# Four-layer conditional residual kernel: rebalanced input queues, tensor-engine warm-up, and expert copies split between Vector and Scalar engines with four output banks

A Trainium2 kernel in raw Bass, reviewed for correctness before it was run.

## The reference

~~~python
import numpy as np
import jax
import jax.numpy as jnp
def _softmax(x, axis=-1):
    return jax.nn.softmax(x, axis=axis)
def _gelu(x):
    return jax.nn.gelu(x, approximate=True)
def _silu(x):
    return jax.nn.silu(x)
def _sigmoid(x):
    return jax.nn.sigmoid(x)
def _layernorm(x, axis=-1, eps=1e-05):
    m = jnp.mean(x, axis=axis, keepdims=True)
    v = jnp.var(x, axis=axis, keepdims=True)
    return (x - m) / jnp.sqrt(v + eps)
def _scatter_add(tgt, idx, src, axis=0):
    return tgt.at[idx].add(src)
def _segment_sum(src, seg, n):
    return jax.ops.segment_sum(src, seg, n)
kernel_name = 'mk_cond_resid_d4_seqx_r8_b2f14b'
def setup_inputs(seed: int=0):
    np.random.seed(seed)
    _w = jnp.asarray
    def _rec_inputs():
        import jax
        import jax.numpy as jnp
        _rk = jax.random.key(seed)
        x = -7.109e-05 + 0.9999 * jax.random.normal(jax.random.fold_in(_rk, 1), (32, 32, 256), jnp.float32)
        _lenS = 32 - jax.random.randint(jax.random.fold_in(_rk, 7), (32,), 0, max(1, 32 // 4) + 1, jnp.int32)
        _lenS2 = 32 - jax.random.randint(jax.random.fold_in(_rk, 8), (32,), 0, max(1, 32 // 4) + 1, jnp.int32)
        itok_B_1_198 = jax.random.randint(jax.random.fold_in(_rk, 11), (32,), 1, 199, jnp.int32)
        itok_B_0_3 = jax.random.randint(jax.random.fold_in(_rk, 12), (32,), 0, 4, jnp.int32)
        itok_B_0_6 = jax.random.randint(jax.random.fold_in(_rk, 13), (32,), 0, 7, jnp.int32)
        itok_B_0_15 = jax.random.randint(jax.random.fold_in(_rk, 14), (32,), 0, 16, jnp.int32)
        return (x, itok_B_1_198, itok_B_0_3, itok_B_0_6, itok_B_0_15)
    x, itok_B_1_198, itok_B_0_3, itok_B_0_6, itok_B_0_15 = _rec_inputs()
    def _L0_cond_setup():
        import jax, jax.numpy as jnp
        import numpy as np
        B, C, T = (128, 32, 256)
        S, D = (200, 32)
        key = jax.random.key(seed)
        k1, k2, k3 = jax.random.split(key, 3)
        x = jax.random.normal(k1, (B, C, T), dtype=jnp.float32)
        conditions = jax.random.randint(k2, (B,), 0, S, dtype=jnp.int64)
        weights = jax.random.normal(k3, (S, C, D), dtype=jnp.float32) / jnp.sqrt(jnp.float32(C))
        return {'x': x, 'conditions': conditions, 'weights': weights}
    _L0_cond_all = _L0_cond_setup()
    _L0_cond_in = {k: v for k, v in _L0_cond_all.items() if k in ('weights',)}
    del _L0_cond_all
    def _L1_cond_setup():
        import jax, jax.numpy as jnp
        import numpy as np
        B, S, D_IN, D_OUT, R, E = (8, 256, 256, 256, 16, 4)
        key = jax.random.key(seed)
        ks = jax.random.split(key, 7)
        x = jax.random.normal(ks[0], (B, S, D_IN), dtype=jnp.float32)
        W_base = jax.random.normal(ks[1], (D_OUT, D_IN), dtype=jnp.float32) * 0.02
        Wt = jax.random.normal(ks[2], (D_IN, D_IN), dtype=jnp.float32) * 0.02
        A = jax.random.normal(ks[3], (E, R, D_IN), dtype=jnp.float32) * 0.02
        B_w = jax.random.normal(ks[4], (E, D_OUT, R), dtype=jnp.float32) * 0.02
        Wp = jax.random.normal(ks[5], (D_OUT, D_OUT), dtype=jnp.float32) * 0.02
        scaling = jnp.ones((E,), dtype=jnp.float32)
        adapter_idx = jax.random.randint(ks[6], (B,), 0, E)
        return {'x': x, 'W_base': W_base, 'Wt': Wt, 'A': A, 'B_w': B_w, 'Wp': Wp, 'scaling': scaling, 'adapter_idx': adapter_idx}
    _L1_cond_all = _L1_cond_setup()
    _L1_cond_in = {k: v for k, v in _L1_cond_all.items() if k in ('W_base', 'Wt', 'A', 'B_w', 'Wp', 'scaling')}
    del _L1_cond_all
    def _L2_cond_setup():
        import jax, jax.numpy as jnp
        import numpy as np
        B, T, D_IN, D_OUT = (16, 256, 256, 256)
        N_ADAPTERS, RANK = (8, 16)
        key = jax.random.key(seed)
        k_x, k_w, k_a, k_b, k_s, k_idx = jax.random.split(key, 6)
        x = jax.random.normal(k_x, (B, T, D_IN), dtype=jnp.float32)
        W = jax.random.normal(k_w, (D_OUT, D_IN), dtype=jnp.float32) * (1.0 / np.sqrt(D_IN))
        A = jax.random.normal(k_a, (N_ADAPTERS, RANK, D_IN), dtype=jnp.float32) * 0.02
        Bm = jax.random.normal(k_b, (N_ADAPTERS, D_OUT, RANK), dtype=jnp.float32) * 0.02
        scalings = jnp.ones((N_ADAPTERS,), dtype=jnp.float32)
        adapter_idx = jax.random.randint(k_idx, (B,), 0, N_ADAPTERS, dtype=jnp.int32)
        return {'x': x, 'W': W, 'A': A, 'Bm': Bm, 'scalings': scalings, 'adapter_idx': adapter_idx}
    _L2_cond_all = _L2_cond_setup()
    _L2_cond_in = {k: v for k, v in _L2_cond_all.items() if k in ('W', 'A', 'Bm', 'scalings')}
    del _L2_cond_all
    def _L3_cond_setup():
        import jax, jax.numpy as jnp
        import numpy as np
        key = jax.random.key(seed)
        k1, k2, k3, k4 = jax.random.split(key, 4)
        B, S, IN, OUT, E = (64, 32, 256, 256, 16)
        bound = 1.0 / np.sqrt(IN)
        x = jax.random.normal(k1, (B, S, IN), dtype=jnp.float32)
        idx = jax.random.randint(k2, (B,), 0, E, dtype=jnp.int64)
        W = jax.random.uniform(k3, (E, IN, OUT), dtype=jnp.float32, minval=-bound, maxval=bound)
        b = jnp.full((E, OUT), 0.1, dtype=jnp.float32)
        return {'x': x, 'id': idx, 'W': W, 'b': b}
    _L3_cond_all = _L3_cond_setup()
    _L3_cond_in = {k: v for k, v in _L3_cond_all.items() if k in ('W', 'b')}
    del _L3_cond_all
    return {'x': x, 'itok_B_1_198': itok_B_1_198, 'itok_B_0_3': itok_B_0_3, 'itok_B_0_6': itok_B_0_6, 'itok_B_0_15': itok_B_0_15, 'L0_cond_weights': _L0_cond_in['weights'], 'L1_cond_W_base': _L1_cond_in['W_base'], 'L1_cond_Wt': _L1_cond_in['Wt'], 'L1_cond_A': _L1_cond_in['A'], 'L1_cond_B_w': _L1_cond_in['B_w'], 'L1_cond_Wp': _L1_cond_in['Wp'], 'L1_cond_scaling': _L1_cond_in['scaling'], 'L2_cond_W': _L2_cond_in['W'], 'L2_cond_A': _L2_cond_in['A'], 'L2_cond_Bm': _L2_cond_in['Bm'], 'L2_cond_scalings': _L2_cond_in['scalings'], 'L3_cond_W': _L3_cond_in['W'], 'L3_cond_b': _L3_cond_in['b']}
def reference(x, itok_B_1_198, itok_B_0_3, itok_B_0_6, itok_B_0_15, L0_cond_weights, L1_cond_W_base, L1_cond_Wt, L1_cond_A, L1_cond_B_w, L1_cond_Wp, L1_cond_scaling, L2_cond_W, L2_cond_A, L2_cond_Bm, L2_cond_scalings, L3_cond_W, L3_cond_b):
    import jax
    import jax.numpy as jnp
    def _L0_cond_ref(x, conditions, weights):
        import jax, jax.numpy as jnp
        import numpy as np
        B, C, T = (128, 32, 256)
        S, D = (200, 32)
        w = weights[conditions]
        return jnp.einsum('bct,bcd->bdt', x, w)
    def _L1_cond_ref(x, W_base, Wt, A, B_w, Wp, scaling, adapter_idx):
        import jax, jax.numpy as jnp
        import numpy as np
        B, S, D_IN, D_OUT, R, E = (8, 256, 256, 256, 16, 4)
        base = jnp.einsum('bsi,oi->bso', x, W_base)
        h = jnp.einsum('bsi,ji->bsj', x, Wt)
        Ab = A[adapter_idx]
        Bb = B_w[adapter_idx]
        sc = scaling[adapter_idx]
        z = jnp.einsum('bsj,brj->bsr', h, Ab)
        l = jnp.einsum('bsr,bor->bso', z, Bb)
        lora_out = jnp.einsum('bso,po->bsp', l, Wp) * sc[:, None, None]
        return base + lora_out
    def _L2_cond_ref(x, W, A, Bm, scalings, adapter_idx):
        import jax, jax.numpy as jnp
        import numpy as np
        B, T, D_IN, D_OUT = (16, 256, 256, 256)
        N_ADAPTERS, RANK = (8, 16)
        H = jnp.einsum('btd,od->bto', x, W)
        A_b = A[adapter_idx]
        B_b = Bm[adapter_idx]
        s_b = scalings[adapter_idx]
        xa = jnp.einsum('btd,brd->btr', x, A_b)
        delta = jnp.einsum('btr,bor->bto', xa, B_b)
        delta = jax.lax.stop_gradient(delta * s_b[:, None, None])
        return H + delta
    def _L3_cond_ref(x, id, W, b):
        import jax, jax.numpy as jnp
        import numpy as np
        Wg = W[id]
        bg = b[id]
        out = jnp.einsum('bsi,bio->bso', x, Wg) + bg[:, None, :]
        return out
    x = x + _L0_cond_ref(x, itok_B_1_198, L0_cond_weights)
    x = x + _L1_cond_ref(x, L1_cond_W_base, L1_cond_Wt, L1_cond_A, L1_cond_B_w, L1_cond_Wp, L1_cond_scaling, itok_B_0_3)
    x = x + _L2_cond_ref(x, L2_cond_W, L2_cond_A, L2_cond_Bm, L2_cond_scalings, itok_B_0_6)
    x = x + _L3_cond_ref(x, itok_B_0_15, L3_cond_W, L3_cond_b)
    return x
_drawn_inputs = setup_inputs
def setup_inputs(seed=0):
    import zlib
    import numpy as np
    out = dict(_drawn_inputs(seed))
    spreads = {'L1_cond_scaling': (1.0, 0.6),
     'L2_cond_scalings': (1.0, 0.6),
     'L3_cond_b': (0.10000000149011612, 0.6)}
    factors = {'L1_cond_Wt': 8.0,
     'L1_cond_A': 8.0,
     'L1_cond_B_w': 8.0,
     'L1_cond_Wp': 8.0,
     'L2_cond_A': 3.424,
     'L2_cond_Bm': 3.43}
    for name, (base, spread) in spreads.items():
        noise = np.random.default_rng([zlib.crc32(name.encode()), seed]).standard_normal(out[name].shape)
        drawn = base * np.exp(spread * noise) if base else spread * noise
        out[name] = jnp.asarray(drawn.astype(out[name].dtype))
    for name, factor in factors.items():
        out[name] = (out[name] * factor).astype(out[name].dtype)
    return out
~~~

## The kernel before

This version passed the check below.

~~~python
from contextlib import ExitStack
import concourse.bass as bass
from concourse import mybir
P = 128
F32 = mybir.dt.float32
I32 = mybir.dt.int32
U32 = mybir.dt.uint32
ALU = mybir.AluOpType
ACT = mybir.ActivationFunctionType
B, C, D = 32, 32, 256
KT = D // P
ROWS = B * C
BG = P // C
G = B // BG
NE1, NE2, NE3, RANK = 4, 8, 16, 16
R1, R2 = NE1 * RANK, NE2 * RANK
RG = BG * RANK
H = P // 2
PAIRS = G // 2
N0 = 200
LOADS3 = 8
EL = NE3 // LOADS3
def cond_resid_kernel(nc, xT, wt, wpT, wb, b2p2, ab, q2, small, ids, w0, w3, b3, out):
    with ExitStack() as ctx:
        def sb(name, shape, dt=F32):
            return ctx.enter_context(nc.sbuf_tensor(name, shape, dt))
        def sem(name):
            return ctx.enter_context(nc.semaphore(name))
        xT_sb = sb("xT_sb", [P, KT, ROWS])
        wt_sb = sb("wt_sb", [P, KT, D])
        wpT_sb = sb("wpT_sb", [P, KT, D])
        b1T_sb = sb("b1T_sb", [P, KT, D])
        b2p2_sb = sb("b2p2_sb", [P, KT, D + R2])
        ab_sb = sb("ab_sb", [P, KT, 2 * R1])
        small_sb = sb("small_sb", [P, 1 + NE2 + 2 + BG])
        ids_sb = sb("ids_sb", [P, 4 * B + PAIRS + G], I32)
        chosen = sb("chosen", [1, 3, B], I32)
        ident = sb("ident", [P, P])
        q2_row = sb("q2_row", [P, PAIRS], I32)
        q2_pair = sb("q2_pair", [P, PAIRS, D])
        w0_bd = sb("w0_bd", [P, G, BG, C])
        bias = sb("bias", [P, G, D])
        mask1 = sb("mask1", [P, PAIRS, 2, BG])
        p1 = sb("p1", [P, KT, R1])
        q1T = sb("q1T", [P, KT, R1])
        b12 = sb("b12", [P, KT, D])
        p2_all = sb("p2_all", [P, KT + 2, R2])
        p2_of = sb("p2_of", [P, G, KT + 1, RG])
        z = [sb("z_even", [P, PAIRS, P]), sb("z_odd", [P, PAIRS, P])]
        qq = [sb("qq_even", [P, PAIRS, D]), sb("qq_odd", [P, PAIRS, D])]
        y_sb = sb("y_sb", [P, G, D])
        x2T = sb("x2T", [P, G, KT, P])
        w3_sb = sb("w3_sb", [P, NE3, KT, D])
        w3_of = sb("w3_of", [P, B, KT, D])
        out_sb = sb("out_sb", [P, G, D])
        banks = [ctx.enter_context(nc.psum_tensor(f"bank{n}", [P, 512], F32)) for n in range(8)]
        p1_ps, q1T_ps = (banks[n][:, 0:KT * 2 * R1].rearrange("p (k r) -> p k r", k=KT) for n in (0, 7))
        bp_ps = [banks[1], banks[2]]
        qb_ps = banks[3]
        z1_ps = banks[4]
        z2_ps = [banks[5], banks[6]]
        y_ps = [banks[0], banks[1]]
        mix_ps = [banks[2], banks[3]]
        out_ps = [banks[4], banks[7]]
        load = {n: sem(f"load_{n}") for n in
                ("ids", "small", "ab", "wt", "wpT", "wb", "b2p2", "x0", "x1", "q2")}
        load_w0 = [sem(f"load_w0_{g}") for g in range(G)]
        load_bias = [sem(f"load_bias_{g}") for g in range(G)]
        load_w3 = [sem(f"load_w3_{n}") for n in range(LOADS3)]
        stored = sem("stored")
        ident_zeroed = sem("ident_zeroed")
        ident_ready = sem("ident_ready")
        w0_zeroed = sem("w0_zeroed")
        z_zeroed = sem("z_zeroed")
        p2_zeroed = sem("p2_zeroed")
        rows_ready = sem("rows_ready")
        chosen_ready = sem("chosen_ready")
        b_ready = sem("b_ready")
        p2_scaled = sem("p2_scaled")
        mask_ready = sem("mask_ready")
        w0_ready = sem("w0_ready")
        p1_done = sem("p1_done")
        q1_done = sem("q1_done")
        bp_done = sem("bp_done")
        qb_done = sem("qb_done")
        p1_ready = sem("p1_ready")
        q1_ready = sem("q1_ready")
        b1p2_ready = sem("b1p2_ready")
        b12_ready = sem("b12_ready")
        q1p2_ready = sem("q1p2_ready")
        q1b2_ready = sem("q1b2_ready")
        q2_ready = sem("q2_ready")
        picked_even = sem("picked_even")
        picked_odd = sem("picked_odd")
        z1_done = sem("z1_done")
        z1_ready = sem("z1_ready")
        z2_done = sem("z2_done")
        z2_ready = sem("z2_ready")
        y_done = sem("y_done")
        y_ready = sem("y_ready")
        mix_done = sem("mix_done")
        mix_ready = sem("mix_ready")
        w3_ready = sem("w3_ready")
        w3_copied = sem("w3_copied")
        out_done = sem("out_done")
        out_ready = sem("out_ready")
        id1 = ids_sb[:, B:2 * B]
        id2_of_row = ids_sb[:, 4 * B:4 * B + PAIRS]
        id3_of_row = ids_sb[:, 4 * B + PAIRS:4 * B + PAIRS + G]
        s1_of_row, s2_all = small_sb[:, 0:1], small_sb[:, 1:1 + NE2]
        block_of_row, rank_of_row = small_sb[:, 1 + NE2:2 + NE2], small_sb[:, 2 + NE2:3 + NE2]
        in_block = small_sb[:, 3 + NE2:3 + NE2 + BG]
        ID0, ID2, ID3 = range(3)
        EXPERTS = {ID0: N0, ID2: NE2, ID3: NE3}
        EVEN, ODD = 0, 1
        Z1 = {EVEN: slice(H, P), ODD: slice(0, H)}
        Z2 = {EVEN: slice(0, H), ODD: slice(H, P)}
        SLOTS = {EVEN: slice(0, KT + 1), ODD: slice(1, KT + 2)}
        B1P2 = {EVEN: (1, 2), ODD: (0, 1)}
        Q1P2 = {EVEN: 0, ODD: 2}
        rows = lambda g: slice(g * P, (g + 1) * P)
        tile = lambda k: slice(k * P, (k + 1) * P)
        def registers(engine, which, b0, n):
            return nc.values_load_multi_w_load_instructions(
                chosen[0:1, which, b0:b0 + n], engines=[engine.engine], min_val=0, max_val=EXPERTS[which] - 1,
                skip_runtime_bounds_check_because="chosen is brought into its range when it is made")[1]
        def pick_p2(copy, g, adapters):
            for q, f in enumerate(adapters):
                yield copy(p2_of[:, g, :, q * RANK:(q + 1) * RANK],
                           p2_all[:, SLOTS[g % 2], bass.ds(f * RANK, RANK)])
        block = ctx.enter_context(nc.Block())
        @block.sync
        def _(sp):
            sp.dma_start(wt_sb[:, :, :], wt).then_inc(load["wt"], 16)
            sp.dma_start(b2p2_sb[:, :, :], b2p2).then_inc(load["b2p2"], 16)
            sp.dma_start(xT_sb[:, 0, :], xT[:, 0, :]).then_inc(load["x0"], 16)
            sp.dma_start(xT_sb[:, 1, :], xT[:, 1, :]).then_inc(load["x1"], 16)
            sp.wait_ge(chosen_ready, 3)
            sp.wait_ge(w0_zeroed, 1)
            for g in range(G):
                for n in range(2 * g, min(2 * g + 2, LOADS3)):
                    e = slice(n * EL, (n + 1) * EL)
                    sp.dma_start(w3_sb[:, e, :, :], w3[:, e, :, :]).then_inc(load_w3[n], 16)
                for q, m in enumerate(registers(sp, ID0, g * BG, BG)):
                    sp.dma_start(w0_bd[q * C:(q + 1) * C, g, q, :],
                                 w0[bass.ds(m, 1), :, :].rearrange("m c d -> (m c) d")).then_inc(load_w0[g], 16)
            for g in range(G):
                sp.wait_ge(out_ready, g + 1)
                sp.dma_start(out[rows(g), :], out_sb[:, g, :]).then_inc(stored, 16)
            sp.wait_ge(stored, 16 * G)
        @block.gpsimd
        def _(pool):
            pool.dma_start(ids_sb[:, :], ids).then_inc(load["ids"], 16)
            pool.dma_start(small_sb[:, :], small).then_inc(load["small"], 16)
            nc.gpsimd.memset(ident[:, :], 0.0).then_inc(ident_zeroed, 1)
            pool.wait_ge(ident_zeroed, 1)
            nc.gpsimd.affine_select(out=ident[:, :], in_=ident[:, :], compare_op=ALU.not_equal, fill=1.0,
                                    base=0, pattern=[[-1, P]], channel_multiplier=1).then_inc(ident_ready, 1)
            pool.wait_ge(rows_ready, 1)
            for j in range(PAIRS):
                nc.gpsimd.indirect_dma_start(
                    out=q2_pair[:, j, :], out_offset=None, in_=q2[:, :],
                    in_offset=bass.IndirectOffsetOnAxis(ap=q2_row[:, j:j + 1].bitcast(U32), axis=0)
                ).then_inc(load["q2"], 16)
            pool.wait_ge(ident_ready, 1)
            for n in range(LOADS3):
                pool.wait_ge(load_w3[n], 16)
                for e in range(n * EL, (n + 1) * EL):
                    diag = w3_sb[:, e, :, :].rearrange("p k (t c) -> p (k t) c", c=P)[:, 0:4:3, :]
                    nc.gpsimd.tensor_tensor(diag, diag, ident[:, :].unsqueeze(1).to_broadcast([P, KT, P]),
                                            ALU.add).then_inc(w3_ready, 1)
            for g in range(G):
                nc.gpsimd.indirect_dma_start(
                    out=bias[:, g, :], out_offset=None, in_=b3[:, :],
                    in_offset=bass.IndirectOffsetOnAxis(ap=id3_of_row[:, g:g + 1].bitcast(U32), axis=0)
                ).then_inc(load_bias[g], 16)
        @block.scalar
        def _(act):
            act.dma_start(ab_sb[:, :, :], ab).then_inc(load["ab"], 16)
            act.dma_start(wpT_sb[:, :, :], wpT).then_inc(load["wpT"], 16)
            act.dma_start(b1T_sb[:, :, :], wb).then_inc(load["wb"], 16)
            act.wait_ge(p1_done, 1)
            nc.scalar.copy(p1[:, :, :], p1_ps[:, :, 0:R1]).then_inc(p1_ready, 1)
            act.wait_ge(q1_done, 1)
            nc.scalar.copy(q1T[:, :, :], q1T_ps[:, :, R1:2 * R1]).then_inc(q1_ready, 1)
            act.wait_ge(chosen_ready, 3)
            adapters = {j: registers(act, ID2, 2 * j * BG, BG) for j in range(PAIRS)}
            act.wait_ge(qb_done, 1)
            nc.scalar.copy(p2_all[H:P, 0, :], qb_ps[H:P, D:D + R2]).then_inc(q1p2_ready, 1)
            nc.scalar.copy(p2_all[0:H, KT + 1, :], qb_ps[0:H, D:D + R2]).then_inc(q1p2_ready, 1)
            act.wait_ge(b1p2_ready, KT)
            act.wait_ge(q1p2_ready, 2)
            act.wait_ge(p2_zeroed, 2)
            for j in range(PAIRS):
                for copied in pick_p2(nc.scalar.copy, 2 * j, adapters[j]):
                    copied.then_inc(picked_even, 1)
            for par in (EVEN, ODD):
                nc.scalar.copy(qq[par][Z1[par], :, :],
                               qb_ps[Z1[par], 0:D].unsqueeze(1).to_broadcast([H, PAIRS, D])).then_inc(q1b2_ready, 1)
            for g in range(G + 1):
                if g < G:
                    act.wait_ge(y_done, g + 1)
                    nc.scalar.copy(y_sb[:, g, :], y_ps[g % 2][:, 0:D]).then_inc(y_ready, 1)
                if g > 0:
                    act.wait_ge(mix_done, g)
                    nc.scalar.copy(x2T[:, g - 1, :, :].rearrange("p k r -> p (k r)"),
                                   mix_ps[(g - 1) % 2][:, 0:D]).then_inc(mix_ready, 1)
        @block.vector
        def _(dve):
            nc.vector.memset(w0_bd[:, :, :, :], 0.0).then_inc(w0_zeroed, 1)
            nc.vector.memset(p2_all[0:H, 0, :], 0.0).then_inc(p2_zeroed, 1)
            nc.vector.memset(p2_all[H:P, KT + 1, :], 0.0).then_inc(p2_zeroed, 1)
            for par in (EVEN, ODD):
                nc.vector.memset(z[par][Z2[par], :, :], 0.0).then_inc(z_zeroed, 1)
            dve.wait_ge(load["ids"], 16)
            for which, first in ((ID0, 0), (ID2, 2 * B), (ID3, 3 * B)):
                nc.vector.tensor_scalar(chosen[:, which, :], ids_sb[0:1, first:first + B], 0.0,
                                        float(EXPERTS[which] - 1), ALU.max, ALU.min).then_inc(chosen_ready, 1)
            dve.wait_ge(load["small"], 16)
            nc.vector.tensor_scalar(q2_row[:, :], id2_of_row, float(RANK), rank_of_row,
                                    ALU.mult, ALU.add).then_inc(rows_ready, 1)
            nc.vector.tensor_scalar(mask1[:, :, :, :].rearrange("p j e q -> p (j e q)"), id1, block_of_row,
                                    s1_of_row, ALU.is_equal, ALU.mult).then_inc(mask_ready, 1)
            dve.wait_ge(ident_ready, 1)
            two_idents = ident[:, :].unsqueeze(1).to_broadcast([P, KT, P])
            dve.wait_ge(load["wb"], 16)
            diag = b1T_sb[:, :, :].rearrange("p k (t c) -> p (k t) c", c=P)[:, 0:4:3, :]
            nc.vector.tensor_tensor(diag, diag, two_idents, ALU.add).then_inc(b_ready, 1)
            dve.wait_ge(load["b2p2"], 16)
            diag = b2p2_sb[:, :, :].rearrange("p k (t c) -> p (k t) c", c=P)[:, 0:5:4, :]
            nc.vector.tensor_tensor(diag, diag, two_idents, ALU.add).then_inc(b_ready, 1)
            for k in range(KT):
                p2 = b2p2_sb[:, k, D:D + R2].rearrange("p (f r) -> p f r", r=RANK)
                nc.vector.tensor_tensor(p2, p2, s2_all.unsqueeze(2).to_broadcast([P, NE2, RANK]),
                                        ALU.mult).then_inc(p2_scaled, 1)
            dve.wait_ge(chosen_ready, 3)
            adapters = {j: registers(dve, ID2, (2 * j + 1) * BG, BG) for j in range(PAIRS)}
            for k in range(KT):
                dve.wait_ge(bp_done, k + 1)
                nc.vector.tensor_copy(p2_all[:, 1 + k, :], bp_ps[k][:, D:D + R2]).then_inc(b1p2_ready, 1)
            for k in range(KT):
                nc.vector.tensor_copy(b12[:, k, :], bp_ps[k][:, 0:D]).then_inc(b12_ready, 1)
            dve.wait_ge(b1p2_ready, KT)
            dve.wait_ge(q1p2_ready, 2)
            dve.wait_ge(p2_zeroed, 2)
            dve.wait_ge(mask_ready, 1)
            for j in range(PAIRS):
                for copied in pick_p2(nc.vector.tensor_copy, 2 * j + 1, adapters[j]):
                    copied.then_inc(picked_odd, 1)
                if j == 1:
                    dve.wait_ge(z1_done, 1)
                    for par in (EVEN, ODD):
                        nc.vector.tensor_tensor(
                            z[par][Z1[par], :, :].rearrange("p j (q c) -> p j q c", q=BG),
                            z1_ps[Z1[par], :].rearrange("p (j q c) -> p j q c", j=PAIRS, q=BG),
                            mask1[Z1[par], :, par, :].unsqueeze(3).to_broadcast([H, PAIRS, BG, C]),
                            ALU.mult).then_inc(z1_ready, 1)
            dve.wait_ge(load["q2"], 16 * PAIRS)
            for par in (EVEN, ODD):
                nc.vector.tensor_copy(qq[par][Z2[par], :, :], q2_pair[Z2[par], :, :]).then_inc(q2_ready, 1)
            dve.wait_ge(z_zeroed, 2)
            for n in range(2):
                dve.wait_ge(z2_done, n + 1)
                for par in (EVEN, ODD):
                    nc.vector.tensor_tensor(
                        z[par][Z2[par], 2 * n:2 * n + 2, :].rearrange("p j (q c) -> p j q c", q=BG),
                        z2_ps[n][Z2[par], 0:2 * P].rearrange("p (j q c) -> p j q c", j=2, q=BG),
                        in_block[Z2[par], :].unsqueeze(1).unsqueeze(3).to_broadcast([H, 2, BG, C]),
                        ALU.mult).then_inc(z2_ready, 1)
                for g in range(4 * n, 4 * n + 4):
                    dve.wait_ge(load_w0[g], 16 * BG)
                    whole = w0_bd[:, g, :, :].rearrange("p q c -> p (q c)")
                    nc.vector.tensor_tensor(whole, whole, ident[:, :], ALU.add).then_inc(w0_ready, 1)
            def copy_experts(g):
                for q, e in enumerate(registers(dve, ID3, g * BG, BG)):
                    nc.vector.tensor_copy(w3_of[:, g * BG + q, :, :].rearrange("p k d -> p (k d)"),
                                          w3_sb[:, bass.ds(e, 1), :, :].rearrange("p e k d -> p (e k d)")
                                          ).then_inc(w3_copied, 1)
            dve.wait_ge(w3_ready, NE3)
            copy_experts(0)
            copy_experts(1)
            for g in range(G):
                if g + 2 < G:
                    copy_experts(g + 2)
                dve.wait_ge(load_bias[g], 16)
                dve.wait_ge(out_done, g + 1)
                nc.vector.tensor_tensor(out_sb[:, g, :], out_ps[g % 2][:, 0:D], bias[:, g, :],
                                        ALU.add).then_inc(out_ready, 1)
        @block.tensor
        def _(pe):
            mm = nc.tensor.matmul
            pe.wait_ge(load["ab"], 16)
            pe.wait_ge(load["wt"], 16)
            for k in range(KT):
                for j in range(KT):
                    last = mm(p1_ps[:, k, :], wt_sb[:, j, tile(k)], ab_sb[:, j, :], start=j == 0, stop=j == KT - 1)
            last.then_inc(p1_done, 1)
            pe.wait_ge(load["wpT"], 16)
            for k in range(KT):
                for j in range(KT):
                    last = mm(q1T_ps[:, k, :], wpT_sb[:, j, tile(k)], ab_sb[:, j, :], start=j == 0, stop=j == KT - 1)
            last.then_inc(q1_done, 1)
            pe.wait_ge(b_ready, 2)
            pe.wait_ge(p2_scaled, KT)
            for k in range(KT):
                for j in range(KT):
                    last = mm(bp_ps[k][:, 0:D + R2], b1T_sb[:, j, tile(k)], b2p2_sb[:, j, :],
                              start=j == 0, stop=j == KT - 1)
                last.then_inc(bp_done, 1)
            pe.wait_ge(q1_ready, 1)
            for j in range(KT):
                for half in (slice(0, H), slice(H, P)):
                    last = mm(qb_ps[half, 0:D + R2], q1T[:, j, :], b2p2_sb[:, j, :], start=j == 0, stop=j == KT - 1)
            last.then_inc(qb_done, 1)
            pe.wait_ge(p1_ready, 1)
            pe.wait_ge(load["x0"], 16)
            pe.wait_ge(load["x1"], 16)
            for k in range(KT):
                xT_pairs = xT_sb[:, k, :].rearrange("p (j e r) -> p j e r", j=PAIRS, e=2)
                for par in (EVEN, ODD):
                    last = mm(z1_ps[Z1[par], :].rearrange("p (j r) -> p j r", j=PAIRS), p1[:, k, :],
                              xT_pairs[:, :, par, :], start=k == 0, stop=k == KT - 1)
            last.then_inc(z1_done, 1)
            def y_from_x(g):
                if g >= 2:
                    pe.wait_ge(y_ready, g - 1)
                for k in range(KT):
                    mm(y_ps[g % 2][:, 0:D], xT_sb[:, k, rows(g)], b12[:, k, :], start=k == 0, stop=False)
            def y_from_z(g):
                j, par = divmod(g, 2)
                pe.wait_ge(z2_ready, 2 * (j // 2) + par + 1)
                mm(y_ps[g % 2][:, 0:D], z[par][:, j, :], qq[par][:, j, :], start=False, stop=True).then_inc(y_done, 1)
            def z2_of(j):
                pe.wait_ge(picked_even, BG * (j + 1))
                pe.wait_ge(picked_odd, BG * (j + 1))
                ps = {par: z2_ps[j // 2][Z2[par], (j % 2) * P:(j % 2 + 1) * P] for par in (EVEN, ODD)}
                for k in range(KT):
                    for par in (EVEN, ODD):
                        mm(ps[par], p2_of[:, 2 * j + par, B1P2[par][k], :], xT_sb[:, k, rows(2 * j + par)],
                           start=k == 0, stop=False)
                pe.wait_ge(z1_ready, 2)
                pe.wait_ge(z_zeroed, 2)
                for par in (EVEN, ODD):
                    last = mm(ps[par], p2_of[:, 2 * j + par, Q1P2[par], :], z[par][:, j, :], start=False, stop=True)
                return last
            def mix(g):
                pe.wait_ge(y_ready, g + 1)
                pe.wait_ge(w0_ready, g + 1)
                if g >= 2:
                    pe.wait_ge(mix_ready, g - 1)
                for k in range(KT):
                    last = mm(mix_ps[g % 2][:, tile(k)], y_sb[:, g, tile(k)],
                              w0_bd[:, g, :, :].rearrange("p q c -> p (q c)"), start=True, stop=True)
                last.then_inc(mix_done, 1)
            pe.wait_ge(b12_ready, KT)
            y_from_x(0)
            y_from_x(1)
            for j in range(PAIRS):
                last = z2_of(j)
                if j % 2:
                    last.then_inc(z2_done, 1)
            pe.wait_ge(q2_ready, 2)
            pe.wait_ge(q1b2_ready, 2)
            y_from_z(0)
            y_from_z(1)
            for g in range(2, G):
                mix(g - 2)
                y_from_x(g)
                y_from_z(g)
            mix(G - 2)
            mix(G - 1)
            for g in range(G):
                pe.wait_ge(mix_ready, g + 1)
                pe.wait_ge(w3_copied, (g + 1) * BG)
                if g >= 2:
                    pe.wait_ge(out_ready, g - 1)
                for k in range(KT):
                    for q in range(BG):
                        last = mm(out_ps[g % 2][q * C:(q + 1) * C, 0:D], x2T[:, g, k, q * C:(q + 1) * C],
                                  w3_of[:, g * BG + q, k, :], start=k == 0, stop=k == KT - 1)
                last.then_inc(out_done, 1)
def kernel(x, itok_B_1_198, itok_B_0_3, itok_B_0_6, itok_B_0_15, L0_cond_weights, L1_cond_W_base, L1_cond_Wt,
           L1_cond_A, L1_cond_B_w, L1_cond_Wp, L1_cond_scaling, L2_cond_W, L2_cond_A, L2_cond_Bm,
           L2_cond_scalings, L3_cond_W, L3_cond_b):
    import numpy as np
    import concourse.bacc as bacc
    from concourse.bass_utils import run_bass_kernel_spmd
    def tiled(a):
        return a.reshape(KT, P, -1).transpose(1, 0, 2)
    def by_group(ids):
        return np.repeat(ids.reshape(G, BG), C, axis=1).T
    x, w0, w3 = np.asarray(x), np.asarray(L0_cond_weights), np.asarray(L3_cond_W)
    id0, id1, id2, id3 = (np.asarray(a) for a in (itok_B_1_198, itok_B_0_3, itok_B_0_6, itok_B_0_15))
    id2_of_row = np.repeat(id2.reshape(PAIRS, 2 * BG), RANK, axis=1).T
    ids = np.concatenate([np.broadcast_to(np.concatenate([id0, id1, id2, id3]), (P, 4 * B)),
                          id2_of_row, by_group(id3)], axis=1)
    s1, s2 = np.asarray(L1_cond_scaling), np.asarray(L2_cond_scalings)
    s1_s2 = np.concatenate([np.tile(np.repeat(s1, RANK), P // R1)[:, None], np.broadcast_to(s2, (P, NE2))], axis=1)
    p = np.arange(P)[:, None]
    blocks = np.concatenate([p % H // RANK, p % RANK, p % H // RANK == np.arange(BG)], axis=1).astype(np.float32)
    a1T = np.asarray(L1_cond_A).reshape(R1, D).T
    bwT = np.asarray(L1_cond_B_w).transpose(1, 0, 2).reshape(D, R1)
    p2 = np.asarray(L2_cond_A).reshape(R2, D).T
    feeds = {
        "xT": tiled(x.reshape(ROWS, D).T),
        "wt": tiled(np.asarray(L1_cond_Wt)),
        "wpT": tiled(np.asarray(L1_cond_Wp).T),
        "wb": tiled(np.asarray(L1_cond_W_base)),
        "b2p2": tiled(np.concatenate([np.asarray(L2_cond_W).T, p2], axis=1)),
        "ab": tiled(np.concatenate([a1T, bwT], axis=1)),
        "q2": np.asarray(L2_cond_Bm).transpose(0, 2, 1).reshape(R2, D),
        "small": np.concatenate([s1_s2, blocks], axis=1),
        "ids": ids,
        "w0": w0,
        "w3": w3.reshape(NE3, KT, P, D).transpose(2, 0, 1, 3),
        "b3": np.asarray(L3_cond_b),
    }
    feeds = {n: np.ascontiguousarray(a) for n, a in feeds.items()}
    nc = bacc.Bacc("TRN2", target_bir_lowering=False, num_devices=1)
    args = [nc.dram_tensor(n, a.shape, mybir.dt.from_np(a.dtype), kind="ExternalInput").ap()
            for n, a in feeds.items()]
    out = nc.dram_tensor("out", (ROWS, D), F32, kind="ExternalOutput").ap()
    cond_resid_kernel(nc, *args, out)
    got = run_bass_kernel_spmd(nc, [feeds], core_ids=[0]).results[0]["out"]
    return got.reshape(B, C, D)
~~~

## The change

The change shortens the critical path of the fused four-layer kernel. Three matmuls on an already zeroed buffer warm the tensor engine while the first loads are in flight, and the `wb` and `x0` loads swap queues so that the early weight products can start sooner. The expert copies of layer 3 run five groups ahead on the Vector engine, the last two groups move to the Scalar engine, and the layer 0 identity adds are spread between them. The output products rotate over four PSUM banks instead of two, so the tensor engine waits less for evacuation.

~~~diff
--- before.py
+++ after.py
@@ -19,8 +19,12 @@
 PAIRS = G // 2
 N0 = 200
 LOADS3 = 8
 EL = NE3 // LOADS3
+EARLY0 = 4
+WARM_UP = 3
+AHEAD3 = 5
+G3_DVE = 6
 def cond_resid_kernel(nc, xT, wt, wpT, wb, b2p2, ab, q2, small, ids, w0, w3, b3, out):
     with ExitStack() as ctx:
         def sb(name, shape, dt=F32):
             return ctx.enter_context(nc.sbuf_tensor(name, shape, dt))
@@ -60,9 +64,9 @@
         z1_ps = banks[4]
         z2_ps = [banks[5], banks[6]]
         y_ps = [banks[0], banks[1]]
         mix_ps = [banks[2], banks[3]]
-        out_ps = [banks[4], banks[7]]
+        out_ps = [banks[4], banks[7], banks[5], banks[6]]
         load = {n: sem(f"load_{n}") for n in
                 ("ids", "small", "ab", "wt", "wpT", "wb", "b2p2", "x0", "x1", "q2")}
         load_w0 = [sem(f"load_w0_{g}") for g in range(G)]
         load_bias = [sem(f"load_bias_{g}") for g in range(G)]
@@ -101,8 +105,9 @@
         mix_done = sem("mix_done")
         mix_ready = sem("mix_ready")
         w3_ready = sem("w3_ready")
         w3_copied = sem("w3_copied")
+        w3_copied_last = sem("w3_copied_last")
         out_done = sem("out_done")
         out_ready = sem("out_ready")
         id1 = ids_sb[:, B:2 * B]
         id2_of_row = ids_sb[:, 4 * B:4 * B + PAIRS]
@@ -127,14 +132,18 @@
         def pick_p2(copy, g, adapters):
             for q, f in enumerate(adapters):
                 yield copy(p2_of[:, g, :, q * RANK:(q + 1) * RANK],
                            p2_all[:, SLOTS[g % 2], bass.ds(f * RANK, RANK)])
+        def copy_experts(copy, g, experts):
+            for q, e in enumerate(experts):
+                yield copy(w3_of[:, g * BG + q, :, :].rearrange("p k d -> p (k d)"),
+                           w3_sb[:, bass.ds(e, 1), :, :].rearrange("p e k d -> p (e k d)"))
         block = ctx.enter_context(nc.Block())
         @block.sync
         def _(sp):
             sp.dma_start(wt_sb[:, :, :], wt).then_inc(load["wt"], 16)
             sp.dma_start(b2p2_sb[:, :, :], b2p2).then_inc(load["b2p2"], 16)
-            sp.dma_start(xT_sb[:, 0, :], xT[:, 0, :]).then_inc(load["x0"], 16)
+            sp.dma_start(b1T_sb[:, :, :], wb).then_inc(load["wb"], 16)
             sp.dma_start(xT_sb[:, 1, :], xT[:, 1, :]).then_inc(load["x1"], 16)
             sp.wait_ge(chosen_ready, 3)
             sp.wait_ge(w0_zeroed, 1)
             for g in range(G):
@@ -177,9 +186,9 @@
         @block.scalar
         def _(act):
             act.dma_start(ab_sb[:, :, :], ab).then_inc(load["ab"], 16)
             act.dma_start(wpT_sb[:, :, :], wpT).then_inc(load["wpT"], 16)
-            act.dma_start(b1T_sb[:, :, :], wb).then_inc(load["wb"], 16)
+            act.dma_start(xT_sb[:, 0, :], xT[:, 0, :]).then_inc(load["x0"], 16)
             act.wait_ge(p1_done, 1)
             nc.scalar.copy(p1[:, :, :], p1_ps[:, :, 0:R1]).then_inc(p1_ready, 1)
             act.wait_ge(q1_done, 1)
             nc.scalar.copy(q1T[:, :, :], q1T_ps[:, :, R1:2 * R1]).then_inc(q1_ready, 1)
@@ -204,8 +213,12 @@
                 if g > 0:
                     act.wait_ge(mix_done, g)
                     nc.scalar.copy(x2T[:, g - 1, :, :].rearrange("p k r -> p (k r)"),
                                    mix_ps[(g - 1) % 2][:, 0:D]).then_inc(mix_ready, 1)
+            act.wait_ge(w3_ready, NE3)
+            for g in range(G3_DVE, G):
+                for copied in copy_experts(nc.scalar.copy, g, registers(act, ID3, g * BG, BG)):
+                    copied.then_inc(w3_copied_last, 1)
         @block.vector
         def _(dve):
             nc.vector.memset(w0_bd[:, :, :, :], 0.0).then_inc(w0_zeroed, 1)
             nc.vector.memset(p2_all[0:H, 0, :], 0.0).then_inc(p2_zeroed, 1)
@@ -222,18 +235,18 @@
             nc.vector.tensor_scalar(mask1[:, :, :, :].rearrange("p j e q -> p (j e q)"), id1, block_of_row,
                                     s1_of_row, ALU.is_equal, ALU.mult).then_inc(mask_ready, 1)
             dve.wait_ge(ident_ready, 1)
             two_idents = ident[:, :].unsqueeze(1).to_broadcast([P, KT, P])
+            dve.wait_ge(load["b2p2"], 16)
+            diag = b2p2_sb[:, :, :].rearrange("p k (t c) -> p (k t) c", c=P)[:, 0:5:4, :]
+            nc.vector.tensor_tensor(diag, diag, two_idents, ALU.add).then_inc(b_ready, 1)
+            for k in range(KT):
+                p2 = b2p2_sb[:, k, D:D + R2].rearrange("p (f r) -> p f r", r=RANK)
+                nc.vector.tensor_tensor(p2, p2, s2_all.unsqueeze(2).to_broadcast([P, NE2, RANK]),
+                                        ALU.mult).then_inc(p2_scaled, 1)
             dve.wait_ge(load["wb"], 16)
             diag = b1T_sb[:, :, :].rearrange("p k (t c) -> p (k t) c", c=P)[:, 0:4:3, :]
             nc.vector.tensor_tensor(diag, diag, two_idents, ALU.add).then_inc(b_ready, 1)
-            dve.wait_ge(load["b2p2"], 16)
-            diag = b2p2_sb[:, :, :].rearrange("p k (t c) -> p (k t) c", c=P)[:, 0:5:4, :]
-            nc.vector.tensor_tensor(diag, diag, two_idents, ALU.add).then_inc(b_ready, 1)
-            for k in range(KT):
-                p2 = b2p2_sb[:, k, D:D + R2].rearrange("p (f r) -> p f r", r=RANK)
-                nc.vector.tensor_tensor(p2, p2, s2_all.unsqueeze(2).to_broadcast([P, NE2, RANK]),
-                                        ALU.mult).then_inc(p2_scaled, 1)
             dve.wait_ge(chosen_ready, 3)
             adapters = {j: registers(dve, ID2, (2 * j + 1) * BG, BG) for j in range(PAIRS)}
             for k in range(KT):
                 dve.wait_ge(bp_done, k + 1)
@@ -258,38 +271,45 @@
             dve.wait_ge(load["q2"], 16 * PAIRS)
             for par in (EVEN, ODD):
                 nc.vector.tensor_copy(qq[par][Z2[par], :, :], q2_pair[Z2[par], :, :]).then_inc(q2_ready, 1)
             dve.wait_ge(z_zeroed, 2)
+            def layer0_residual(g):
+                dve.wait_ge(load_w0[g], 16 * BG)
+                whole = w0_bd[:, g, :, :].rearrange("p q c -> p (q c)")
+                nc.vector.tensor_tensor(whole, whole, ident[:, :], ALU.add).then_inc(w0_ready, 1)
             for n in range(2):
                 dve.wait_ge(z2_done, n + 1)
                 for par in (EVEN, ODD):
                     nc.vector.tensor_tensor(
                         z[par][Z2[par], 2 * n:2 * n + 2, :].rearrange("p j (q c) -> p j q c", q=BG),
                         z2_ps[n][Z2[par], 0:2 * P].rearrange("p (j q c) -> p j q c", j=2, q=BG),
                         in_block[Z2[par], :].unsqueeze(1).unsqueeze(3).to_broadcast([H, 2, BG, C]),
                         ALU.mult).then_inc(z2_ready, 1)
-                for g in range(4 * n, 4 * n + 4):
-                    dve.wait_ge(load_w0[g], 16 * BG)
-                    whole = w0_bd[:, g, :, :].rearrange("p q c -> p (q c)")
-                    nc.vector.tensor_tensor(whole, whole, ident[:, :], ALU.add).then_inc(w0_ready, 1)
-            def copy_experts(g):
-                for q, e in enumerate(registers(dve, ID3, g * BG, BG)):
-                    nc.vector.tensor_copy(w3_of[:, g * BG + q, :, :].rearrange("p k d -> p (k d)"),
-                                          w3_sb[:, bass.ds(e, 1), :, :].rearrange("p e k d -> p (e k d)")
-                                          ).then_inc(w3_copied, 1)
+                if n == 0:
+                    for g in range(EARLY0):
+                        layer0_residual(g)
             dve.wait_ge(w3_ready, NE3)
-            copy_experts(0)
-            copy_experts(1)
+            for g in range(AHEAD3):
+                for copied in copy_experts(nc.vector.tensor_copy, g, registers(dve, ID3, g * BG, BG)):
+                    copied.then_inc(w3_copied, 1)
+                if EARLY0 + g < G:
+                    layer0_residual(EARLY0 + g)
             for g in range(G):
-                if g + 2 < G:
-                    copy_experts(g + 2)
+                if AHEAD3 + g < G3_DVE:
+                    ahead = AHEAD3 + g
+                    for copied in copy_experts(nc.vector.tensor_copy, ahead, registers(dve, ID3, ahead * BG, BG)):
+                        copied.then_inc(w3_copied, 1)
                 dve.wait_ge(load_bias[g], 16)
                 dve.wait_ge(out_done, g + 1)
-                nc.vector.tensor_tensor(out_sb[:, g, :], out_ps[g % 2][:, 0:D], bias[:, g, :],
+                nc.vector.tensor_tensor(out_sb[:, g, :], out_ps[g % len(out_ps)][:, 0:D], bias[:, g, :],
                                         ALU.add).then_inc(out_ready, 1)
         @block.tensor
         def _(pe):
             mm = nc.tensor.matmul
+            pe.wait_ge(w0_zeroed, 1)
+            zeros = w0_bd[:, :, :, :].rearrange("p g q c -> p (g q c)")
+            for _ in range(WARM_UP):
+                mm(z2_ps[0][:, 0:2 * P], zeros[:, 0:P], zeros[:, 0:2 * P], start=True, stop=True)
             pe.wait_ge(load["ab"], 16)
             pe.wait_ge(load["wt"], 16)
             for k in range(KT):
                 for j in range(KT):
@@ -370,14 +390,17 @@
             mix(G - 2)
             mix(G - 1)
             for g in range(G):
                 pe.wait_ge(mix_ready, g + 1)
-                pe.wait_ge(w3_copied, (g + 1) * BG)
-                if g >= 2:
-                    pe.wait_ge(out_ready, g - 1)
+                if g < G3_DVE:
+                    pe.wait_ge(w3_copied, (g + 1) * BG)
+                else:
+                    pe.wait_ge(w3_copied_last, (g + 1 - G3_DVE) * BG)
+                if g >= len(out_ps):
+                    pe.wait_ge(out_ready, g + 1 - len(out_ps))
                 for k in range(KT):
                     for q in range(BG):
-                        last = mm(out_ps[g % 2][q * C:(q + 1) * C, 0:D], x2T[:, g, k, q * C:(q + 1) * C],
+                        last = mm(out_ps[g % len(out_ps)][q * C:(q + 1) * C, 0:D], x2T[:, g, k, q * C:(q + 1) * C],
                                   w3_of[:, g * BG + q, k, :], start=k == 0, stop=k == KT - 1)
                 last.then_inc(out_done, 1)
 def kernel(x, itok_B_1_198, itok_B_0_3, itok_B_0_6, itok_B_0_15, L0_cond_weights, L1_cond_W_base, L1_cond_Wt,
            L1_cond_A, L1_cond_B_w, L1_cond_Wp, L1_cond_scaling, L2_cond_W, L2_cond_A, L2_cond_Bm,
~~~

## The check

The check is the build for the chip, then a run in the instruction-level simulator with its race detector on. The run must end, and the outputs must be finite and agree with the reference within bounds. The ways it can end:

A. it passes
B. a data race: two accesses to the same memory (SBUF, PSUM or DRAM) that nothing orders, a PSUM bank conflict among them
C. a semaphore race: a wait that different increments can meet, or an increment or clear that is not ordered with a wait and can change what the wait sees
D. deadlock or hang: instructions wait on each other for ever, whether the build finds the cycle, the simulator stops, or the run times out
E. NaN or inf turns up in an output or on the way
F. wrong values: finite, but they differ from the reference by more than the check allows
G. a read of memory that was never written or still holds another tile's data, or an access out of bounds
H. the build refuses the kernel: no space, an operand or instruction that the hardware rules do not allow, or a check of the builder such as low-precision accumulation
I. the chip stops the program with an error

## The review, before the run

**Least trusted place: the warm-up operands.** The tensor engine now begins with `pe.wait_ge(w0_zeroed, 1)` and then runs `mm(z2_ps[0][:, 0:2 * P], zeros[:, 0:P], zeros[:, 0:2 * P], ...)` three times. `zeros` is not a buffer of its own. It is `w0_bd` flattened to 8·4·32 = 1024 columns. Columns 0..255 are groups 0 and 1 of the layer 0 block-diagonal weights.

The same bytes are written by the sync queue: `sp.dma_start(w0_bd[q * C:(q + 1) * C, g, q, :], ...)`. For g = 0 and q = 0 this is partitions 0..31, columns 0..31, which both warm-up operands read. For g = 1 it is columns 128..255, inside the moving operand.

Before these DMAs, SP waits only on `chosen_ready` ≥ 3 and `w0_zeroed` ≥ 1. Both are incremented by DVE, and DVE has waited only for the `ids` load by then. SP's earlier DMAs wait for nothing. No PE increment reaches SP before it issues the group 0 and 1 loads.

`w0_zeroed` therefore releases the PE reads and the DMA writes together: a write-after-read pair with no order. The later path PE → `z2_done` → DVE orders the DVE identity add after the warm-up, but not the DMA.

Timing probably puts the reads first, because the ids load, the register loads and the DMA latency come before the write. That is not an order. The values do not matter either: the product is discarded, so neither a wrong result nor a NaN would appear. A detector that follows semaphores should report it. The earlier code orders its buffer reuse explicitly, even on one engine (`pool.wait_ge(ident_zeroed, 1)`), and this read has no such guard.

**Warm-up output.** Bank 5 is overwritten by `z2_of(0)` on the same engine with `start=True`, which clears the written bits. Safe.

**Output banks.** `out_ps` is now banks 4, 7, 5, 6.
- The last DVE reads of z2 in banks 5 and 6 increment `z2_ready`. `y_from_z(7)` waits for 2·1+1+1 = 4, all of them, before the output matmuls.
- Banks 4 and 7 are covered by `z1_ready` and `q1_ready`, as before.
- Reuse at g = 4..7 waits for `out_ready` 1..4, matching the read of group g−4.

**Expert copies.** DVE copies groups 0..4, then group 5 in the g = 0 trip, giving 24 increments. PE asks for at most 6·4 = 24. ACT copies groups 6 and 7, and `w3_copied_last` is asked for 4 and then 8. The `w3_of` regions are disjoint. ACT waits `w3_ready` ≥ 16 and earlier `chosen_ready` ≥ 3.

**Layer 0 adds.** Groups 0..3 follow n = 0, and groups 4..7 come in the first four trips of the copy loop. That is 8 `w0_ready` increments in order, and `mix(g)` asks for g+1.

**Deadlock.** DVE waits for `w3_ready` before adds 4..7, but Pool and SP reach that point without PE. ACT's final copies come after its mix loop, which needs `w0_ready` and PE. The DVE g = 0 trip waits for an output that needs only groups already copied. No cycle.

**Queue swap and reordered adds.** `wb` and `x0` keep their semaphores and consumers. `b_ready` still totals 2 and `p2_scaled` 2. The b2p2 diagonal uses column blocks 0 and 4 of 6, away from the scaled blocks 2 and 5.

**Build and numerics.** One extra semaphore and eight ACT register loads are modest. The 256-column fp32 warm-up output fits a bank. ACT's copy with a register offset was already used for `p2_all`. The fp32 copies change no values.

Chances: A 0.13, B 0.80, C 0.01, D 0.02, E 0.005, F 0.01, G 0.01, H 0.01, I 0.005.

Forecast: B

## The result

The version failed with a data race.

~~~text
RaceCondition: Single-core race (core 0)
WRITE(w0_bd) without proper synchronization with prior op READ(w0_bd) which is PE instruction #3, but this WRITE is only synchronized with PE instructions through #0. The current op is SDMA packets on HWDGE queue of SP (qSPDynamicHW) engines 0,1,2,3,4,5,6,7,8,9,10,11,12,13,14,15 (#6 on engine 0).
Prior Instruction I-1152 :  PE Matmult out=[dt.float32@bank5_set:[[512, 128], [1, 256]]] in=[dt.float32@w0_bd_set:[[1024, 128], [1, 256]], dt.float32@w0_bd_set:[[1024, 128], [1, 128]]] start_tensor_calc=True stop_tensor_calc=True tile_size=(128, 128) tile_position=(0, 0) 
Current Instruction I-73 :  SP DMACopy out=[dt.float32@w0_bd_set:[[1024, 32], [1, 32]], R64[SP_bcreg0_lo:SP_bcreg0_hi]] in=[dt.float32@w0_set:R[SP_tmp_71][[32, 32], [1, 32]], R64[SP_bcreg0_lo:SP_bcreg0_hi]] queue=qSPDynamicHW mode=Copy oob_is_err=True cce_op=AluOpType.bypass single_packet=False ant_dge_precooked=True  update:S[load_w0_0]+=16
~~~

## The repair

A later version passed the same check. Against the failing version:

~~~diff
--- before.py
+++ after.py
@@ -39,6 +39,7 @@
         small_sb = sb("small_sb", [P, 1 + NE2 + 2 + BG])
         ids_sb = sb("ids_sb", [P, 4 * B + PAIRS + G], I32)
         chosen = sb("chosen", [1, 3, B], I32)
+        zeros = sb("zeros", [P, 2 * P])
         ident = sb("ident", [P, P])
         q2_row = sb("q2_row", [P, PAIRS], I32)
         q2_pair = sb("q2_pair", [P, PAIRS, D])
@@ -74,6 +75,7 @@
         stored = sem("stored")
         ident_zeroed = sem("ident_zeroed")
         ident_ready = sem("ident_ready")
+        zeros_ready = sem("zeros_ready")
         w0_zeroed = sem("w0_zeroed")
         z_zeroed = sem("z_zeroed")
         p2_zeroed = sem("p2_zeroed")
@@ -220,6 +222,7 @@
                     copied.then_inc(w3_copied_last, 1)
         @block.vector
         def _(dve):
+            nc.vector.memset(zeros[:, :], 0.0).then_inc(zeros_ready, 1)
             nc.vector.memset(w0_bd[:, :, :, :], 0.0).then_inc(w0_zeroed, 1)
             nc.vector.memset(p2_all[0:H, 0, :], 0.0).then_inc(p2_zeroed, 1)
             nc.vector.memset(p2_all[H:P, KT + 1, :], 0.0).then_inc(p2_zeroed, 1)
@@ -305,8 +308,7 @@
         @block.tensor
         def _(pe):
             mm = nc.tensor.matmul
-            pe.wait_ge(w0_zeroed, 1)
-            zeros = w0_bd[:, :, :, :].rearrange("p g q c -> p (g q c)")
+            pe.wait_ge(zeros_ready, 1)
             for _ in range(WARM_UP):
                 mm(z2_ps[0][:, 0:2 * P], zeros[:, 0:P], zeros[:, 0:2 * P], start=True, stop=True)
             pe.wait_ge(load["ab"], 16)
~~~

## Which parts matter

Each of these was run through the same check:

- only the part of the repair at lines 42 to 42 (from `ident = sb("ident", [P, P])`) of the failing version: failed with a data race, as before
- only the part of the repair at lines 77 to 77 (from `w0_zeroed = sem("w0_zeroed")`) of the failing version: failed with a data race, as before
- the repair without its part at lines 223 to 223 (from `nc.vector.memset(w0_bd[:, :, :, :], 0.0).then_inc(w0_zeroed, 1)`) of the failing version: deadlocked ("DeadlockException: Deadlock detected! / simulate(): machine quiescent with 23 timeline(s) still parked — deadlock: /   core 0 I-1150: parked on DeviceAcquire { device: Engine { engine: PE, component: WAIT_STAGE }, role: OTHER, parts: DeviceParts { mask: 65535, mode: 0 } }")
- the repair without its part at lines 308 to 309 (from `pe.wait_ge(w0_zeroed, 1)`) of the failing version: failed with a data race, as before

## Why

The fault is a new reader of `w0_bd` that nothing orders against the existing DMA writer. The change adds three warm-up matmuls at the head of the tensor program. Their operands are a view, `zeros = w0_bd[:, :, :, :].rearrange("p g q c -> p (g q c)")`. A row has 8·4·32 = 1024 columns. The moving operand reads columns 0..255 on all 128 partitions and the stationary operand reads columns 0..127. At 128 columns per group, that covers all of groups 0 and 1.

The sync queue writes the real weights into the same bytes with `sp.dma_start(w0_bd[q * C:(q + 1) * C, g, q, :], ...)`. Before the first of these, SP waits only for `chosen_ready` at 3 and `w0_zeroed` at 1. DVE increments both, and by then DVE has waited only for the `ids` load, which Pool starts with no wait in front of it. No PE increment is anywhere in that chain.

`w0_zeroed` therefore orders the memset before the matmuls and the memset before the DMAs. It orders nothing between the matmuls and the DMAs. The DMA write may land before, during or after the matmul read.

The message says this. The prior operation is a PE `Matmult` into `bank5` whose two inputs are `w0_bd` with 256 and 128 columns. The current operation is an SP DMA of 32 columns on 32 partitions that updates `load_w0_0`, so it belongs to group 0. The write is "only synchronized with PE instructions through #0" while the read is "PE instruction #3". In code order SP issues `wt`, `b2p2`, `wb`, `x1` and two `w3` loads first. If "#6 on engine 0" counts from zero, the DMA is the q = 0 block. The printed pattern shows no offset to confirm that.

The repair gives the warm-up its own buffer. DVE fills it with `nc.vector.memset(zeros[:, :], 0.0).then_inc(zeros_ready, 1)`, PE waits with `pe.wait_ge(zeros_ready, 1)`, and the `w0_bd` view goes away. The DMA and the warm-up then share no bytes, so no order is needed. This is a cure and not a silenced check. PE's remaining reads of `w0_bd`, in `mix`, come after `load_w0` and `w0_ready`.

The partial runs fit.
- The allocation alone, or the semaphore alone, still races, because the tensor program still builds `zeros` from `w0_bd`.
- The repair without the change at lines 308 to 309 also still races: the memset and the semaphore exist, but PE does not use them.
- The repair without the memset line deadlocks. In code order the waiter, `pe.wait_ge(zeros_ready, 1)`, is the first line of the tensor program after `mm` is bound. Its only increment would have been the first DVE instruction, which is missing. The message shows a PE instruction parked; engines that need PE results are then stuck behind it.

The memset and the switch of the tensor program work as a pair, and the two declarations supply the buffer and the semaphore that they use. The queue swap, four output banks, split expert copies and moved identity adds are untouched by the repair, and the repaired version passes with them.

Not settled: whether keeping the view and making SP wait for a PE increment after the last warm-up matmul would also pass (not run), and whether the memset must come before the other DVE memsets (not run).

## On a chip

By the code, wrong output is not to be expected: a late warm-up would read finite weights in place of zeros, and its product in bank 5 is fully overwritten by `z2_of(0)` and `z2_of(1)` on the same engine before DVE reads it. The Trainium skill's "SBUF — State Buffer" page says DMA and engine accesses to SBUF use separate ports and cannot conflict, so the overlap itself should cost nothing. No chip run is shown; the missing order is real, but here the harm falls on a discarded value.

## The review in hindsight

The review named the fault and the letter. The deciding step was listing what SP waits for before its first `w0_bd` DMA and finding that "No PE increment reaches SP before it issues the group 0 and 1 loads". It then saw that `w0_zeroed` "releases the PE reads and the DMA writes together", and it did not accept likely timing or the discarded product as an order. The tool's message repeats each point: PE read, SP write, group 0, no synchronisation with PE.

One flaw, which does not touch the verdict: it says bank 5 "is overwritten by `z2_of(0)`". That call writes only columns 0..127, through `(j % 2) * P:(j % 2 + 1) * P`. Columns 128..255 are overwritten by `z2_of(1)`. The conclusion stands, because DVE reads the bank only after `z2_done`, which is incremented after `z2_of(1)`.

## What to carry to other kernels

When a change borrows an existing buffer as dummy data, list every later writer of those bytes, DMA queues included, and find the wait that carries the new reader's completion to each. A semaphore that releases both the new reader and the writer orders neither against the other. A result that nobody uses does not excuse the read: the race detector rejects the missing order even if no value is harmed. A private buffer removes the need for that order, but the reader must still be ordered after the buffer's write, as here by an increment on the write and a wait for it, and must really read that buffer.
